# A change to a kernel

A Trainium2 kernel in raw Bass for eight cores. Each change is traced through the code before it is run; then its result is given, and at the end why.

## The inputs

From the reference program:

~~~python
kernel_name = 'mk_seq_preln_d1_jaxref_1024_931f25'
def setup_inputs(seed: int = 0):
    np.random.seed(seed)
    _w = jnp.asarray
    def _L0_attn_setup():
        import jax, jax.numpy as jnp
        import numpy as np
        from jax.scipy.linalg import solve_triangular
        B, T, D = (4, 8192, 1024)
        HEAD_DIM = 128
        CHUNK = 64
        key = jax.random.key(seed)
        ks = jax.random.split(key, 8)
        H = D // HEAD_DIM
        x = jax.random.normal(ks[0], (B, T, D), dtype=jnp.float32)
        W_write = jax.random.normal(ks[1], (D, D), dtype=jnp.float32) * 0.02
        W_gate = jax.random.normal(ks[2], (H, D), dtype=jnp.float32) * 0.02
        W_out = jax.random.normal(ks[3], (D, D), dtype=jnp.float32) * 0.02
        W_beta = jax.random.normal(ks[4], (H, D), dtype=jnp.float32) * 0.02
        W_alpha = jax.random.normal(ks[5], (H, D), dtype=jnp.float32) * 0.02
        u = jax.random.uniform(ks[6], (H,), dtype=jnp.float32)
        dt = jnp.exp(u * (jnp.log(jnp.float32(0.1)) - jnp.log(jnp.float32(0.001))) + jnp.log(jnp.float32(0.001)))
        dt_bias = dt + jnp.log(-jnp.expm1(-dt))
        A_log = jnp.log(jax.random.uniform(ks[7], (H,), dtype=jnp.float32, minval=0.001, maxval=16.0))
        return {'x': x, 'W_write': W_write, 'W_gate': W_gate, 'W_out': W_out, 'W_beta': W_beta, 'W_alpha': W_alpha, 'dt_bias': dt_bias, 'A_log': A_log}
    _L0_attn_in = _L0_attn_setup()
    def _L0_ffn_setup():
        import jax, jax.numpy as jnp
        import numpy as np
        NUM_EXPERTS = 4
        key = jax.random.key(seed)
        ks = jax.random.split(key, 8)
        B, L, H = (8, 2048, 1024)
        F = 4 * H
        s = 0.02
        x = jax.random.normal(ks[0], (B, L, H), dtype=jnp.float32)
        Wr = jax.random.normal(ks[1], (H, NUM_EXPERTS), dtype=jnp.float32) * s
        br = jnp.zeros((NUM_EXPERTS,), dtype=jnp.float32)
        We1 = jax.random.normal(ks[2], (NUM_EXPERTS, H, F), dtype=jnp.float32) * s
        be1 = jnp.zeros((NUM_EXPERTS, F), dtype=jnp.float32)
        We2 = jax.random.normal(ks[3], (NUM_EXPERTS, F, H), dtype=jnp.float32) * s
        be2 = jnp.zeros((NUM_EXPERTS, H), dtype=jnp.float32)
        return {'x': x, 'Wr': Wr, 'br': br, 'We1': We1, 'be1': be1, 'We2': We2, 'be2': be2}
    _L0_ffn_in = _L0_ffn_setup()
    _d = {
        "L0_attn_x": _L0_attn_in["x"],
        "L0_attn_W_write": _L0_attn_in["W_write"],
        "L0_attn_W_gate": _L0_attn_in["W_gate"],
        "L0_attn_W_out": _L0_attn_in["W_out"],
        "L0_attn_W_beta": _L0_attn_in["W_beta"],
        "L0_attn_W_alpha": _L0_attn_in["W_alpha"],
        "L0_attn_dt_bias": _L0_attn_in["dt_bias"],
        "L0_attn_A_log": _L0_attn_in["A_log"],
        "L0_ffn_Wr": _L0_ffn_in["Wr"],
        "L0_ffn_br": _L0_ffn_in["br"],
        "L0_ffn_We1": _L0_ffn_in["We1"],
        "L0_ffn_be1": _L0_ffn_in["be1"],
        "L0_ffn_We2": _L0_ffn_in["We2"],
        "L0_ffn_be2": _L0_ffn_in["be2"],
    }
    _x0 = _d["L0_attn_x"]
    _d["L0_attn_x"] = jax.random.normal(jax.random.fold_in(jax.random.key(seed), 1), (8, 2048, 1024), dtype=_x0.dtype)
    del _x0
    return _d
~~~

## The kernel

This version passes the check below. Parts that the changes do not touch are left out, as marked.

~~~python
from contextlib import ExitStack
import numpy as np
import concourse.bass as bass
import concourse.mybir as mybir
from concourse.bass_utils import run_bass_kernel_spmd
F32 = mybir.dt.float32
BF16 = mybir.dt.bfloat16
I32 = mybir.dt.int32
U16 = mybir.dt.uint16
AF = mybir.ActivationFunctionType
ALU = mybir.AluOpType
AX = mybir.AxisListType
D = 1024
H = 8
KC = 8
# ... lines 16 to 53 left out
def build_nc(T):
    NCH = T // 128
# ... lines 56 to 73 left out
    with ExitStack() as st:
        def sem(name):
            return st.enter_context(nc.semaphore(name))
        w1 = [st.enter_context(nc.sbuf_tensor("w1_%d" % i, [128, NE * 512], BF16)).ap() for i in range(8)]
# ... lines 78 to 84 stand in the diff
        pos = [0]
        def take(cols, dt=F32):
            a = pos[0]
            pos[0] = a + (cols * size[dt] + 3) // 4 * 4
            assert pos[0] <= ABYTES, pos[0]
            return views[dt][:, a // size[dt]: a // size[dt] + cols]
        def take3(a, b, dt=F32):
            return take(a * b, dt).rearrange("p (a b) -> p a b", a=a)
        identb = take(128, BF16)
# ... lines 94 to 99 left out
        h1T = take(NT * 512, BF16).rearrange("p (s f t) -> p s f t", s=NT, f=4)
        h1 = take3(2, 512, BF16)
        oh8 = take3(NT, 128, BF16)
        bes = take(1024, BF16)
        be2s, be1s = bes[0:8], bes[32:40, 0:512]
        b1c = take(2 * 4 * NT).rearrange("p (b f s) -> p b f s", b=2, f=4)
        yacc = take3(NT, 1024)
# ... lines 107 to 112 stand in the diff
        pre = take(2 * (NCH + 1) * 4).rearrange("p (a n e) -> p a n e", a=2, n=NCH + 1)
        cge = take3(4, NCH)
        padt, bast = take(4), take(4)
        slot = take3(NCH, 4)
        slt, slp = take(NCH), take(NCH)
        geb = take3(NCH, 20)
        sidf = take(NCH)
        rhs57 = take(NCH * 57, BF16).rearrange("p (n c s) -> p n c s", n=NCH, c=3)
# ... lines 121 to 126 left out
        upto, after, ones = take(128), take(128), take(128)
        masked = take(128, BF16)
# ... lines 129 to 133 left out
        xr = take3(2, 1040, BF16)
        xsh = take3(2, 1040, BF16)
        xre = take3(2, 1024)
        xT = take(2 * 1024, BF16).rearrange("p (b k i) -> p b k i", b=2, k=KC)
# ... lines 138 to 151 left out
        dtE = take3(H, 128)
        EM = take(H * 256).rearrange("p (h a i) -> p h a i", h=H, a=2)
        kk, qq, qe = take3(H, 128, BF16), take3(H, 128, BF16), take3(H, 128, BF16)
        ken, kdw = take3(2, 1024, BF16), take3(2, 1024, BF16)
        KQ = take(H * 256, BF16).rearrange("p (h a i) -> p h a i", h=H, a=2)
        qeT = take(2 * 1024, BF16).rearrange("p (b h i) -> p b h i", b=2, h=H)
# ... lines 158 to 164 stand in the diff
        Sb = take(2 * 1024, BF16).rearrange("p (b h i) -> p b h i", b=2, h=H)
        x2 = take(1024)
        x2n = take(1024, BF16)
        junk = take(1024, BF16)
        sb6 = take3(2, 6)
        q2, l2, nm2 = take(1), take(1), take(1)
# ... lines 171 to 177 stand in the diff
        pkb = [p.bitcast(BF16) for p in pk]
        filled = [sem("filled%d" % i) for i in range(8)]
        emptied = [sem("emptied%d" % i) for i in range(8)]
        unit = {}
        turns = [0] * 8
        step = {"all": 0}
        def place(ring, *name):
            b = step["all"] % 8
            step["all"] += 1
            unit[name] = (b, turns[b])
            turns[b] += 1
            return unit[name]
# ... lines 190 to 192 left out
        def is_out(*name):
            b, j = unit[name]
            return emptied[b], j + 1
# ... lines 196 to 207 left out
        a_xln, v_sta, v_nm2, a_x2n = sem("a_xln"), sem("v_sta"), sem("v_nm2"), sem("a_x2n")
        v_ln2, v_rt = sem("v_ln2"), sem("v_rt")
        v_oh, v_ei, v_op, v_idx, v_oh8 = sem("v_oh"), sem("v_ei"), sem("v_op"), sem("v_idx"), sem("v_oh8")
        a_set, a_rn, a_ln, a_gb, a_r2 = sem("a_set"), sem("a_rn"), sem("a_ln"), sem("a_gb"), sem("a_r2")
        a_ee = sem("a_ee")
        g_set, g_dec, g_sd, g_dt, g_kq, g_sb, g_xres = (sem("g_set"), sem("g_dec"), sem("g_sd"), sem("g_dt"), sem("g_kq"),
                                                 sem("g_sb"), sem("g_xres"))
        g_em, g_qe, g_ken, g_r1, g_kdw, g_sc = (sem("g_em"), sem("g_qe"), sem("g_ken"), sem("g_r1"),
# ... lines 216 to 218 left out
        def prog_sync(e):
# ... lines 220 to 225 left out
            e.dma_start(xr_d[0:1], Sb.rearrange("p b h i -> p (b h i)")[0:1, 0:1040].bitcast(U16)).then_inc(d_z, 16)
            for it in range(-2, NCH + 2):
# ... lines 228 to 240 left out
                if 2 <= c < NCH:
                    e.wait_ge(a_xln, c - 1)
                    e.dma_start(xb[:, c % 2], dr["x"][c * 128:(c + 1) * 128]).then_inc(d_x[c % 2], 16)
                if 0 <= o < NCH:
                    if o >= 2:
                        e.wait_ge(*is_out("OP", o - 2, 1))
                    e.dma_start(xre[:, o % 2], dr["x"][o * 128:(o + 1) * 128]).then_inc(d_re[o % 2], 16)
                if a < NCH:
                    e.wait_ge(a_xln, a + 1)
                    e.dma_start(xr_d[a * 128 + 1:a * 128 + 129], xr[:, a % 2].bitcast(U16)).then_inc(d_xr, 16)
# ... lines 251 to 260 left out
                if 0 <= o < NCH:
                    e.wait_ge(*is_out("OP", o, 0))
                    e.wait_ge(*is_out("OP", o, 1))
                    e.dma_start(x2_d[o * 128:(o + 1) * 128], x2).then_inc(d_x2, 16)
            e.wait_ge(v_idx, 1)
# ... lines 266 to 271 left out
        def kept(k):
            return 128 - 2 ** k if k >= 4 else 128
# ... lines 274 to 280 stand in the diff
                e.wait_ge(*is_out("Q", n, k - 1, g))
# ... lines 282 to 290 stand in the diff
                if 2 <= k:
                    e.wait_ge(*is_out("P", n, k - 1, g))
                rows = 96 if k == 6 else 128
                for i, h in enumerate(hs):
                    m = e.matmul(pk[b][:, i * 128:i * 128 + kept(k)], P(h)[0:rows], Q(h)[0:rows, 0:kept(k)],
                                 start=True, stop=True)
                m.then_inc(filled[b], 1)
            if k <= 5:
                b, j = place("n", "P", n, k, g)
                e.wait_ge(emptied[b], j)
# ... lines 301 to 317 stand in the diff
            for h in range(8):
                m = e.transpose(pkb[b][:, h * 128:(h + 1) * 128], src(h), identb)
            m.then_inc(filled[b], 1)
        def pe_state(e, name, n, g, lhs, rhs, lhs2=None, rhs2=None):
            b, j = place("s", name, n, g)
            e.wait_ge(emptied[b], j)
            for i in range(4):
                h = 4 * g + i
                m = e.matmul(pk[b][:, i * 128:(i + 1) * 128], lhs(h), rhs(h), start=True, stop=lhs2 is None)
                if lhs2 is not None:
                    m = e.matmul(pk[b][:, i * 128:(i + 1) * 128], lhs2(h), rhs2(h), start=False, stop=True)
            m.then_inc(filled[b], 1)
        def pe_wide(e, name, n, half, lhs, w):
            b, j = place("s", name, n, half)
            e.wait_ge(emptied[b], j)
            for k in range(KC):
                m = e.matmul(pk[b][:, :], lhs(k), w[k][:, half * 512:(half + 1) * 512],
                             start=(k == 0), stop=(k == KC - 1))
            m.then_inc(filled[b], 1)
        def pe_gram(e, n, hp):
            b, j = place("s", "GA", n, hp)
            e.wait_ge(emptied[b], j)
            for i in range(2):
                h = 2 * hp + i
# ... lines 342 to 347 stand in the diff
            for it in range(-2, NCH + 1):
                n, b_, d, a = it, it + 1, it - 1, it + 2
                okn, okb, okd, oka = 0 <= n < NCH, 0 <= b_ < NCH, 0 <= d < NCH, a < NCH
                dp, bp, ap = d % 2, b_ % 2, a % 2
# ... lines 352 to 362 stand in the diff
                    if b_ == 0:
                        e.wait_ge(d_c, 16 * 6)
                    e.wait_ge(g_dec, b_ + 1)
                    b, j = place("s", "DS", b_)
                    e.wait_ge(emptied[b], j)
                    e.matmul(pk[b][:, 0:8], upto, dcy[:, bp], start=True, stop=True)
                    e.matmul(pk[b][:, 8:16], after, dcy[:, bp], start=True, stop=True)
                    e.matmul(pk[b][:, 16:24], ones, dcy[:, bp], start=True, stop=True).then_inc(filled[b], 1)
# ... lines 371 to 389 stand in the diff
                    pe_state(e, "B", d, 0, lambda h: kdw[:, dp, h * 128:(h + 1) * 128], lambda h: uu[:, h])
# ... lines 391 to 424 stand in the diff
                    e.wait_ge(emptied[b], j)
# ... lines 426 to 439 stand in the diff
                    if d == 0:
# ... lines 441 to 456 stand in the diff
                if a == 1:
                    e.wait_ge(d_ww, 128)
                    pe_wide(e, "V", 0, 0, lambda k: xT[:, 0, k], ww)
                    pe_wide(e, "V", 0, 1, lambda k: xT[:, 0, k], ww)
# ... lines 461 to 467 stand in the diff
                    for hp in range(4):
# ... lines 469 to 475 stand in the diff
            pe_ffn(e, expert)
        def pe_expert(e, expert, s):
# ... lines 478 to 480 left out
        def pe_route(e):
            e.wait_ge(v_oh, 1)
            b, j = place("s", "RK", 0)
            e.wait_ge(emptied[b], j)
            e.matmul(pk[b][:, 0:64], beforeb, ohb.rearrange("p n e -> p (n e)"), start=True, stop=True)
            e.matmul(pk[b][:, 64:128], onesb, ohb.rearrange("p n e -> p (n e)"),
                     start=True, stop=True).then_inc(filled[b], 1)
# ... lines 488 to 493 left out
            e.wait_ge(emptied[b], j)
# ... lines 495 to 497 left out
            m.then_inc(filled[b], 1)
# ... lines 499 to 504 left out
        def pe_gathered(e, s):
            e.wait_ge(d_xg[s % NSTG], 16 * (s // NSTG + 1))
            b, j = place("f", "xs", s)
            e.wait_ge(emptied[b], j)
            for k in range(KC):
                m = e.transpose(pkb[b][:, k * 128:(k + 1) * 128], stage[:, s % NSTG, k * 128:(k + 1) * 128], identb)
            m.then_inc(filled[b], 1)
        def pe_ffn(e, expert):
            e.wait_ge(v_oh8, 1)
            for g in range(FG):
# ... lines 515 to 517 left out
                e.wait_ge(emptied[b], j)
# ... lines 519 to 521 left out
                m.then_inc(filled[b], 1)
                if g == 0:
                    pe_gathered(e, 0)
                for s in range(NT + 1):
                    if s < NT:
                        if g == 0:
                            if s + 1 < NT:
                                pe_gathered(e, s + 1)
                            e.wait_ge(*is_out("xs", s))
                        b, j = place("f", "h1", g, s)
                        e.wait_ge(emptied[b], j)
# ... lines 533 to 537 left out
                        m.then_inc(filled[b], 1)
                        give_back(e, first, x)
                    if s > 0:
                        t = s - 1
                        e.wait_ge(*is_out("h1", g, t))
                        b, j = place("f", "hT", g, t)
                        e.wait_ge(emptied[b], j)
# ... lines 545 to 547 left out
                        m.then_inc(filled[b], 1)
# ... lines 549 to 551 left out
                for s in range(NT):
                    e.wait_ge(*is_out("hT", g, s))
                    first = len(nc.allocations)
                    x = e.snap(expert[s].val).with_bounds(min_val=0, max_val=512 * (NE - 1))
                    for half in range(2):
                        hd = slice(half * 512, half * 512 + 512)
                        b, j = place("f", "y", g, s, half)
                        e.wait_ge(emptied[b], j)
# ... lines 560 to 564 left out
                        m.then_inc(filled[b], 1)
                    give_back(e, first, x)
        def act_out(e, dst, src, *name):
            b, j = unit[name]
            e.wait_ge(filled[b], j + 1)
            e.copy(dst, src(b)).then_inc(emptied[b], 1)
        def flat(b):
            return pk[b].rearrange("p (h i) -> p h i", i=128)
        def flatb(b):
            return pkb[b].rearrange("p (h i) -> p h i", i=128)
        def act_square(e, n, k):
# ... lines 576 to 582 stand in the diff
        def prog_scalar(e):
            e.wait_ge(d_up, 16)
            for it in range(-2, NCH + 2):
                n, b_, d, a = it, it + 1, it - 1, it + 2
                okn, okb, okd, oka = 0 <= n < NCH, 0 <= b_ < NCH, 0 <= d < NCH, a < NCH
                r = it - 2
# ... lines 589 to 599 stand in the diff
                    e.activation(ee[:, b_ % 3], pk[b][:, 0:24], AF.Exp).then_inc(emptied[b], 1)
                if oka:
# ... lines 602 to 605 left out
                    e.activation(xr[:, a % 2, 1024:1040].bitcast(F32), l9[:, a % 2, 0:8], AF.Exp, scale=-0.5,
                                 bias=up20).then_inc(a_rn, 1)
                if it == -2:
                    e.wait_ge(d_c, 16 * 6)
                    e.activation(nexpa, nexpa, AF.Exp).then_inc(a_set, 1)
# ... lines 611 to 631 stand in the diff
                    act_square(e, n, 4)
                if okb:
                    for hp in range(4 if b_ else 0):
                        e.wait_ge(*is_out("GA", b_ - 1, hp))
# ... lines 636 to 647 stand in the diff
                    e.drain()
# ... lines 649 to 654 stand in the diff
                        e.wait_ge(d_x2n, 16 * r)
                    e.activation(x2n, x2, AF.Identity, scale=st2[:, r % 2], bias=nm2).then_inc(a_x2n, 1)
                if oka:
# ... lines 658 to 660 left out
                if okn:
                    act_square(e, n, 6)
# ... lines 663 to 669 stand in the diff
                    if g == 0 and s + 1 < NT:
                        act_out(e, xsT[:, :, (s + 1) * 128:(s + 2) * 128], flatb, "xs", s + 1)
                    b, j = unit["h1", g, s]
                    e.wait_ge(filled[b], j + 1)
                    e.copy(h1[:, s % 2], pk[b]).then_inc(emptied[b], 1)
        def dve_norm_sums(v, a):
            x = xb[:, a % 2]
            v.wait_ge(d_x[a % 2], 16 * (a // 2 + 1))
            for h in range(H):
                v.bn_stats(s6[:, h], x[:, h * 128:(h + 1) * 128])
        def dve_norm(v, a):
# ... lines 681 to 693 left out
            v.scalar_tensor_tensor(dmv, dsq, 64.0, s6[:, :, 2::3], ALU.mult, ALU.add)
            v.drain()
            v.tensor_reduce(q[:, 0:8], dmv, AX.X, ALU.add)
            v.drain()
            v.tensor_scalar(q[:, 0:8], q[:, 0:8], r2, 1e-24, ALU.mult, ALU.max).then_inc(v_q9, 1)
        def dve_shift(v, a):
            m, s = mv[:, a % 2], sta[:, a]
# ... lines 701 to 715 stand in the diff
            v.tensor_copy(dst, src(b)).then_inc(emptied[b], 1)
        def dve_gram(v, n, hp):
            b, j = unit["GA", n, hp]
            v.wait_ge(filled[b], j + 1)
            hs = slice(2 * hp, 2 * hp + 2)
            v.tensor_tensor(PA[:, n % 2, hs].rearrange("p h a i -> p (h a i)"), pk[b],
                            EM[:, hs].rearrange("p h a i -> p (h a i)"), ALU.mult).then_inc(emptied[b], 1)
        def dve_x2(v, d, half):
            b, j = unit["OP", d, half]
            v.wait_ge(filled[b], j + 1)
            hd = slice(half * 512, half * 512 + 512)
            v.tensor_tensor(x2[:, hd], pk[b], xre[:, d % 2, hd], ALU.add).then_inc(emptied[b], 1)
        def dve_v(v, a, half):
            b, j = unit["V", a, half]
            v.wait_ge(filled[b], j + 1)
            v.tensor_tensor(vt[:, a % 3, half * 512:(half + 1) * 512].rearrange("p (h i) -> p h i", i=128), flat(b),
                            col(gb[:, a % 2, 8 + 4 * half:12 + 4 * half]), ALU.mult).then_inc(emptied[b], 1)
        def dve_ln2(v, d):
# ... lines 734 to 738 left out
            v.tensor_scalar(q2, mv[:, 2 + d % 2, 1:2], 1e-5, None, ALU.add).then_inc(v_ln2, 1)
        def dve_dot(v, r, k):
            v.scalar_tensor_tensor(junk, x2, 1.0, wr[:, k], ALU.mult, ALU.mult, accum_out=lgr[:, k:k + 1])
            v.drain()
# ... lines 743 to 746 left out
        def dve_logits(v, r):
# ... lines 748 to 750 left out
            v.scalar_tensor_tensor(lg[:, r, 1:4], lgr[:, 5:8], q, br[:, 1:4], ALU.mult, ALU.subtract).then_inc(v_rt, 1)
        def dve_router_set(v):
            v.wait_ge(d_wr, 16)
            v.tensor_tensor(wr[:, 1:4], wr[:, 1:4], wr[:, 0:1].broadcast_to([128, 3, 1024]), ALU.subtract)
            v.tensor_tensor(br[:, 1:4], br[:, 1:4], br[:, 0:1].broadcast_to([128, 3]), ALU.subtract)
            v.memset(lg, 0.0)
            v.wait_ge(d_bl, 32)
# ... lines 758 to 764 stand in the diff
            v.drain()
        def prog_vector(v):
            dve_norm_sums(v, 0)
            dve_norm(v, 0)
            for it in range(-2, NCH + 2):
                n, b_, d, a = it, it + 1, it - 1, it + 2
                okn, okb, okd, oka = 0 <= n < NCH, 0 <= b_ < NCH, 0 <= d < NCH, a < NCH
                r = it - 2
# ... lines 773 to 789 stand in the diff
                        if g == 0:
                            v.wait_ge(g_sd, d + 1)
# ... lines 792 to 805 stand in the diff
                    if a == 0:
                        v.wait_ge(d_c, 16 * 6)
                        v.wait_ge(a_set, 1)
                        v.tensor_scalar(nexpa, nexpa, -1.0, None, ALU.mult)
                    v.wait_ge(filled[b], j + 1)
                    v.tensor_tensor(w, pk[b][:, 0:24], bias24, ALU.add).then_inc(emptied[b], 1)
# ... lines 812 to 826 stand in the diff
                    v.scalar_tensor_tensor(nsp[:, a % 2, 0:16], w[:, 0:16], 0.0, lnu[:, a % 2, 0:16],
# ... lines 828 to 833 stand in the diff
                        v.wait_ge(d_x2, 16 * d)
# ... lines 835 to 847 stand in the diff
                if oka and a:
# ... lines 849 to 851 left out
                    dve_v(v, 0, 1)
# ... lines 853 to 859 stand in the diff
            for g in range(FG):
                b, j = unit["B1", g]
                v.wait_ge(filled[b], j + 1)
                v.tensor_copy(b1c[:, g % 2].rearrange("p f s -> p (f s)"), pk[b][:, 0:4 * NT]).then_inc(emptied[b], 1)
                v.drain()
                for s in range(NT):
                    b, j = unit["hT", g, s]
                    v.wait_ge(filled[b], j + 1)
# ... lines 868 to 870 left out
                    m.then_inc(emptied[b], 1)
                for s in range(NT):
                    if g == 0 and s % 4 == 0:
                        v.wait_ge(d_yg[s // 4], 16 * min(4, NT - s))
                    for half in range(2):
                        b, j = unit["y", g, s, half]
                        hd = slice(half * 512, half * 512 + 512)
                        v.wait_ge(filled[b], j + 1)
                        v.tensor_tensor(yacc[:, s, hd], pk[b], yacc[:, s, hd], ALU.add).then_inc(emptied[b], 1)
# ... lines 880 to 885 stand in the diff
            v.drain()
# ... lines 887 to 899 left out
            v.wait_ge(filled[b], j + 1)
# ... lines 901 to 931 left out
            v.tensor_tensor(slot, pk[b][:, 0:64].rearrange("p (n e) -> p n e", e=4), pre[:, cur, 0:NCH],
                            ALU.add).then_inc(emptied[b], 1)
# ... lines 934 to 956 left out
            v.wait_ge(filled[b], j + 1)
            v.tensor_copy(eft.rearrange("p a s -> p (a s)"), pk[b][:, 0:57]).then_inc(emptied[b], 1)
# ... lines 959 to 962 left out
            v.tensor_copy(gidx, ide[:, 1]).then_inc(v_idx, 1)
            v.tensor_scalar(oh8[0:40], col(ide[0:40, 0]), cols[0:40, 1:2], None, ALU.is_equal).then_inc(v_oh8, 1)
            v.tensor_add(ide[:, 2], ide[:, 1], ide[:, 2])
            v.drain()
            v.tensor_copy(sidx, ide[:, 2]).then_inc(v_oh8, 1)
        def pool_by_head(e, dst, src, s):
            return e.tensor_tensor(dst.rearrange("p (h i) -> p h i", i=128) if len(dst.shape) == 2 else dst,
                                   src.rearrange("p (h i) -> p h i", i=128), col(s), ALU.mult)
# ... lines 971 to 983 left out
        def prog_gpsimd(e):
            e.memset(S, 0.0)
            e.memset(Sb.rearrange("p b h i -> p (b h i)"), 0.0).then_inc(g_set, 1)
            e.dma_start(identb, dr["c_ident"]).then_inc(d_id, 16)
            e.dma_start(masked, dr["c_masked"]).then_inc(d_id, 16)
# ... lines 989 to 993 left out
            for it in range(-2, NCH + 1):
                n, b_, d, a = it, it + 1, it - 1, it + 2
                okn, okb, okd = 0 <= n < NCH, 0 <= b_ < NCH, 0 <= d < NCH
                bp = b_ % 2
# ... lines 998 to 1003 left out
                if okb:
                    e.wait_ge(v_dec, b_ + 1)
                    e.tensor_mul(dcy[:, bp], nsp[:, bp, 16:24], nexpa).then_inc(g_dec, 1)
# ... lines 1007 to 1009 left out
                if okb:
                    e.wait_ge(g_dec, b_ + 1)
                    if b_:
                        e.wait_ge(g_em, b_)
                    e.tensor_tensor(dtE, upto[:, None].broadcast_to([128, H, 128]), col(dcy[:, bp]),
                                    ALU.mult).then_inc(g_dt, 1)
                    if b_ == 0:
                        for k in range(KC):
                            e.dma_start(wo[k], dr["woT"][k * 128:(k + 1) * 128]).then_inc(d_wo, 16)
                    e.wait_ge(*is_out("DS", b_))
                    e.wait_ge(d_sh[bp], 16 * (b_ // 2 + 1))
                    s = scl[:, bp]
                    x, xs = xr[:, bp], xsh[:, bp]
                    rn, rs = x[:, 1024:1040].bitcast(F32), xs[:, 1024:1040].bitcast(F32)
                    e.tensor_mul(s[:, 0:8], gb[:, bp, 8:16], rs)
                    e.tensor_mul(s[:, 8:16], gb[:, bp, 0:8], rn).then_inc(g_sc, 1)
                    e.wait_ge(g_sc, 2 * b_ + 1)
                    e.tensor_mul(s[:, 16:24], s[:, 8:16], ee[:, b_ % 3, 0:8])
                    e.tensor_mul(s[:, 24:32], s[:, 0:8], ee[:, b_ % 3, 0:8])
                    e.tensor_mul(s[:, 32:40], s[:, 0:8], ee[:, b_ % 3, 8:16]).then_inc(g_sc, 1)
# ... lines 1030 to 1035 stand in the diff
                    e.tensor_copy(Sb[:, d % 2], S).then_inc(g_sb, 1)
                    e.wait_ge(d_re[d % 2], 16 * (d // 2 + 1))
                    e.wait_ge(v_sta, d + 1)
# ... lines 1039 to 1050 stand in the diff
                                    ALU.add).then_inc(g_r1, 1)
                    pool_by_head(e, kdw[:, bp], xs[:, 0:1024], s[:, 32:40]).then_inc(g_kdw, 1)
            e.wait_ge(*is_full("OP", NCH - 1, 1))
# ... lines 1054 to 1058 left out
            e.wait_ge(v_idx, 1)
            for s in range(NT):
                if s >= NSTG:
                    e.wait_ge(*is_full("xs", s - NSTG))
# ... lines 1063 to 1069 left out
            for s in range(NT - NSTG, NT):
                if s == 15:
                    e.wait_ge(*is_full("xs", NT - 1))
# ... lines 1073 to 1079 left out
            e.wait_ge(v_oh8, 2)
            for s in range(NT):
                e.wait_ge(*is_out("y", FG - 1, s, 0))
                e.wait_ge(*is_out("y", FG - 1, s, 1))
# ... lines 1084 to 1115 left out
~~~

## The check

Each version is built for the chip and then run in the instruction-level simulator with its race detector on. The run must end, and the outputs must be finite and agree with the reference within bounds. A version can fail by a data race, a semaphore race, a deadlock, NaN or inf, wrong values, a read of memory that it has not written, or a refusal by the build. The simulator fills memory that was never written with NaN and refuses most reads of bytes that still belong to an earlier tile. The race detector takes semaphore waits and drains, with what follows from them, as order. Queue order serves between TensorE's matmuls and transposes, except in the row-tile case below; on another engine it does not order a compute instruction's write after an earlier compute instruction's read, whatever the distance. It also counts as data races, when nothing orders them, two engines on one PSUM bank and 32-partition quadrant, reads included; two matmuls from different row tiles of one tiling mode into one bank and quadrant; and two Pool instructions in which different Q7 cores both read or both write the same 16 partitions, the cores being counted from each operand's start partition. A wait on an engine's compute instruction covers its earlier compute instructions. Most reads of SBUF or PSUM bytes last written under another tensor's name are refused, padding included.

## Change 1, to the kernel above

~~~diff
--- before.py
+++ after.py
@@ -78,7 +78,7 @@
         w2 = [st.enter_context(nc.sbuf_tensor("w2_%d" % i, [128, NE * 512], BF16)).ap() for i in range(8)]
         ww = [w2[k // 2][:, k % 2 * 1024:k % 2 * 1024 + 1024] for k in range(8)]
         wo = [w2[4 + k // 2][:, k % 2 * 1024:k % 2 * 1024 + 1024] for k in range(8)]
-        ABYTES = 147200 - 416
+        ABYTES = 147264
         arena = st.enter_context(nc.sbuf_tensor("arena", [128, ABYTES // 4], F32)).ap()
         views = {F32: arena, BF16: arena.bitcast(BF16), I32: arena.bitcast(I32)}
         size = {F32: 4, BF16: 2, I32: 4}
@@ -107,6 +107,7 @@
         stage = yacc.rearrange("p s d -> p (s d)").bitcast(BF16)[:, 30 * 1024: 38 * 1024].rearrange(
             "p (s d) -> p s d", s=NSTG)
         pos[0] = base
+        onesb = take(128, BF16)
         mx, eq = take(NCH), take3(NCH, 4)
         ohf, ohb = take3(NCH, 4), take3(NCH, 4, BF16)
         anyp = take3(2, NCH)
@@ -158,7 +159,7 @@
         PA = take(2 * H * 256, BF16).rearrange("p (b h a i) -> p b h a i", b=2, h=H, a=2)
         Q0, R1 = take3(H, 128, BF16), take3(H, 128, BF16)
         Pk = take(2 * 1024, BF16).rearrange("p (b h i) -> p b h i", b=2, h=H)
-        Qk = take(2 * 1024, BF16).rearrange("p (b h i) -> p b h i", b=2, h=H)
+        Qk = take(3 * 1024, BF16).rearrange("p (b h i) -> p b h i", b=3, h=H)
         Rk = take(2 * 1024, BF16).rearrange("p (b h i) -> p b h i", b=2, h=H)
         WT, uu, oT = take3(H, 128, BF16), take3(H, 128, BF16), take3(H, 128, BF16)
         S, Sd = take3(H, 128), take3(H, 128)
@@ -171,7 +172,7 @@
         st2 = take3(2, 1)
         lgr = take(8)
         iota = take(128)
-        beforeb, onesb = take(128, BF16), take(128, BF16)
+        beforeb = take(128, BF16)
         be_f = take(160)
         be_h, be_l = take(160, BF16), take(160, BF16)
         pk = [st.enter_context(nc.psum_tensor("bank%d" % i, [128, 512], F32)).ap() for i in range(8)]
@@ -274,7 +275,7 @@
         def pe_square(e, n, k, g):
             p = (k - 1) % 2
             hs = range(4 * g, 4 * g + 4)
-            w, low = kept(k - 1), 128 - kept(k - 1)
+            w = kept(k - 1)
             if k == 1:
                 e.wait_ge(*is_out("Q0", n))
             else:
@@ -282,9 +283,7 @@
             def P(h):
                 return PA[:, n % 2, h, 0] if k == 1 else Pk[:, p, h]
             def Q(h):
-                return Q0[:, h] if k == 1 else Qk[:, p, h]
-            def R(h):
-                return R1[:, h] if k == 2 else Rk[:, n % 2, h]
+                return Q0[:, h] if k == 1 else Qk[:, (k - 1) % 3, h]
             if k <= 6:
                 b, j = place("n", "Q", n, k, g)
                 e.wait_ge(emptied[b], j)
@@ -301,17 +300,22 @@
                 for i, h in enumerate(hs):
                     m = e.matmul(pk[b][0:w, i * 128:(i + 1) * 128], Q(h)[:, 0:w], P(h), start=True, stop=True)
                 m.then_inc(filled[b], 1)
-            if k >= 2:
-                if k == 2:
-                    e.wait_ge(g_r1, n + 1)
-                else:
-                    e.wait_ge(*is_out("R", n, k - 1, g))
-                b, j = place("n", "R", n, k, g)
-                e.wait_ge(emptied[b], j)
-                for i, h in enumerate(hs):
-                    m = e.matmul(pk[b][0:w, i * 128 + low:(i + 1) * 128], Q(h)[:, 0:w], R(h)[:, low:],
-                                 start=True, stop=True)
-                m.then_inc(filled[b], 1)
+        def pe_inverse(e, n, k, g):
+            w, low = kept(k - 1), 128 - kept(k - 1)
+            def R(h):
+                return R1[:, h] if k == 2 else Rk[:, n % 2, h]
+            e.wait_ge(*is_out("Q", n, k - 1, g))
+            if k == 2:
+                e.wait_ge(g_r1, n + 1)
+            else:
+                e.wait_ge(*is_out("R", n, k - 1, g))
+            b, j = place("n", "R", n, k, g)
+            e.wait_ge(emptied[b], j)
+            for i in range(4):
+                h = 4 * g + i
+                m = e.matmul(pk[b][0:w, i * 128 + low:(i + 1) * 128], Qk[:, (k - 1) % 3, h, 0:w], R(h)[:, low:],
+                             start=True, stop=True)
+            m.then_inc(filled[b], 1)
         def pe_transposes(e, name, n, src):
             b, j = place("s", name, n)
             e.wait_ge(emptied[b], j)
@@ -342,6 +346,12 @@
                 m = e.matmul(pk[b][:, i * 256:(i + 1) * 256], KQ[:, h, 0], KQ[:, h].rearrange("p a i -> p (a i)"),
                              start=True, stop=True)
             m.then_inc(filled[b], 1)
+        def pe_decay(e, n, g):
+            b, j = place("s", "E", n, g)
+            e.wait_ge(emptied[b], j)
+            e.matmul(pk[b][:, :], after, dtE[:, 4 * g:4 * g + 4].rearrange("p h i -> p (h i)"), start=True, stop=False)
+            e.matmul(flat(b), identb, masked[:, None].broadcast_to([128, 4, 128]),
+                     start=False, stop=True).then_inc(filled[b], 1)
         def prog_tensor(e):
             e.wait_ge(g_set, 1)
             e.wait_ge(d_id, 48)
@@ -352,11 +362,8 @@
                 if okn:
                     pe_square(e, n, 1, 0)
                 if okd:
-                    e.wait_ge(g_ken, d + 1)
-                    e.wait_ge(*is_out("R", d, 7, 0))
-                    pe_state(e, "WT", d, 0, lambda h: ken[:, dp, h * 128:(h + 1) * 128], lambda h: Rk[:, dp, h])
-                    e.wait_ge(*is_out("R", d, 7, 1))
-                    pe_state(e, "WT", d, 1, lambda h: ken[:, dp, h * 128:(h + 1) * 128], lambda h: Rk[:, dp, h])
+                    pe_inverse(e, d, 7, 0)
+                    pe_inverse(e, d, 7, 1)
                 if okn:
                     pe_square(e, n, 1, 1)
                 if okb:
@@ -371,19 +378,38 @@
                 if okn:
                     pe_square(e, n, 2, 0)
                 if okd:
+                    e.wait_ge(g_ken, d + 1)
+                    e.wait_ge(*is_out("R", d, 7, 0))
+                    pe_state(e, "WT", d, 0, lambda h: ken[:, dp, h * 128:(h + 1) * 128], lambda h: Rk[:, dp, h])
+                    e.wait_ge(*is_out("R", d, 7, 1))
+                    pe_state(e, "WT", d, 1, lambda h: ken[:, dp, h * 128:(h + 1) * 128], lambda h: Rk[:, dp, h])
+                if okn:
+                    pe_square(e, n, 2, 1)
+                if okn:
+                    pe_square(e, n, 3, 0)
+                    pe_inverse(e, n, 2, 0)
+                if okd:
                     e.wait_ge(*is_out("WT", d, 0))
                     if d:
                         e.wait_ge(g_sb, d)
                     pe_state(e, "U", d, 0, lambda h: Rk[:, dp, h], lambda h: vt[:, d % 3, h * 128:(h + 1) * 128],
                              lambda h: WT[:, h], lambda h: Sb[:, 1 - dp, h])
                 if okn:
-                    pe_square(e, n, 2, 1)
+                    pe_square(e, n, 3, 1)
+                    pe_inverse(e, n, 2, 1)
                 if okd:
                     e.wait_ge(*is_out("WT", d, 1))
                     pe_state(e, "U", d, 1, lambda h: Rk[:, dp, h], lambda h: vt[:, d % 3, h * 128:(h + 1) * 128],
                              lambda h: WT[:, h], lambda h: Sb[:, 1 - dp, h])
-                if okn:
-                    pe_square(e, n, 3, 0)
+                if oka:
+                    e.wait_ge(a_xln, a + 1)
+                    pe_transposes(e, "xT", a, lambda h: xr[:, ap, h * 128:(h + 1) * 128])
+                if okn:
+                    pe_square(e, n, 4, 0)
+                    pe_inverse(e, n, 3, 0)
+                if okb:
+                    e.wait_ge(g_dt, b_ + 1)
+                    pe_decay(e, b_, 0)
                 if okd:
                     e.wait_ge(g_kdw, d + 1)
                     e.wait_ge(*is_out("U", d, 0))
@@ -391,34 +417,10 @@
                     e.wait_ge(*is_out("U", d, 1))
                     pe_state(e, "B", d, 1, lambda h: kdw[:, dp, h * 128:(h + 1) * 128], lambda h: uu[:, h])
                 if okn:
-                    pe_square(e, n, 3, 1)
-                if okd:
-                    e.wait_ge(*is_out("QE", d))
-                    pe_state(e, "OT", d, 0, lambda h: Sb[:, 1 - dp, h], lambda h: qeT[:, dp, h],
-                             lambda h: uu[:, h], lambda h: PA[:, dp, h, 1])
-                if oka:
-                    e.wait_ge(a_xln, a + 1)
-                    pe_transposes(e, "xT", a, lambda h: xr[:, ap, h * 128:(h + 1) * 128])
-                if okn:
-                    pe_square(e, n, 4, 0)
-                if okb:
-                    e.wait_ge(g_dt, b_ + 1)
-                    b, j = place("s", "E", b_, 0)
-                    e.wait_ge(emptied[b], j)
-                    e.matmul(pk[b][:, :], after, dtE[:, 0:4].rearrange("p h i -> p (h i)"), start=True, stop=False)
-                    e.matmul(flat(b), identb, masked[:, None].broadcast_to([128, 4, 128]),
-                             start=False, stop=True).then_inc(filled[b], 1)
-                if okd:
-                    pe_state(e, "OT", d, 1, lambda h: Sb[:, 1 - dp, h], lambda h: qeT[:, dp, h],
-                             lambda h: uu[:, h], lambda h: PA[:, dp, h, 1])
-                if okn:
                     pe_square(e, n, 4, 1)
-                if okb:
-                    b, j = place("s", "E", b_, 1)
-                    e.wait_ge(emptied[b], j)
-                    e.matmul(pk[b][:, :], after, dtE[:, 4:8].rearrange("p h i -> p (h i)"), start=True, stop=False)
-                    e.matmul(flat(b), identb, masked[:, None].broadcast_to([128, 4, 128]),
-                             start=False, stop=True).then_inc(filled[b], 1)
+                    pe_inverse(e, n, 3, 1)
+                if okb:
+                    pe_decay(e, b_, 1)
                 if oka:
                     e.wait_ge(*is_out("xT", a))
                     b, j = place("s", "G", a)
@@ -426,14 +428,31 @@
                     for k in range(KC):
                         m = e.matmul(pk[b][:, 0:24], xT[:, ap, k], wg[:, k], start=(k == 0), stop=(k == KC - 1))
                     m.then_inc(filled[b], 1)
+                if okd:
+                    e.wait_ge(*is_out("QE", d))
+                    pe_state(e, "OT", d, 0, lambda h: Sb[:, 1 - dp, h], lambda h: qeT[:, dp, h],
+                             lambda h: uu[:, h], lambda h: PA[:, dp, h, 1])
                 if okn:
                     pe_square(e, n, 5, 0)
+                    pe_inverse(e, n, 4, 0)
                 if okb:
                     e.wait_ge(g_kq, b_ + 1)
                     pe_transposes(e, "K", b_, lambda h: kk[:, h])
                     pe_transposes(e, "QT", b_, lambda h: qq[:, h])
                 if okn:
                     pe_square(e, n, 5, 1)
+                    pe_inverse(e, n, 4, 1)
+                if okd:
+                    pe_state(e, "OT", d, 1, lambda h: Sb[:, 1 - dp, h], lambda h: qeT[:, dp, h],
+                             lambda h: uu[:, h], lambda h: PA[:, dp, h, 1])
+                if okn:
+                    pe_square(e, n, 6, 0)
+                    pe_inverse(e, n, 5, 0)
+                if okb:
+                    e.wait_ge(*is_out("K", b_))
+                    e.wait_ge(*is_out("QT", b_))
+                    pe_gram(e, b_, 0)
+                    pe_gram(e, b_, 1)
                 if okd:
                     e.wait_ge(*is_out("OT", d, 0))
                     e.wait_ge(*is_out("OT", d, 1))
@@ -441,16 +460,8 @@
                         e.wait_ge(d_wo, 128)
                     pe_wide(e, "OP", d, 0, lambda k: oT[:, k], wo)
                 if okn:
-                    pe_square(e, n, 6, 0)
-                if okb:
-                    e.wait_ge(*is_out("K", b_))
-                    e.wait_ge(*is_out("QT", b_))
-                    pe_gram(e, b_, 0)
-                    pe_gram(e, b_, 1)
-                if okd:
-                    pe_wide(e, "OP", d, 1, lambda k: oT[:, k], wo)
-                if okn:
                     pe_square(e, n, 6, 1)
+                    pe_inverse(e, n, 5, 1)
                 if okb:
                     pe_gram(e, b_, 2)
                     pe_gram(e, b_, 3)
@@ -461,7 +472,9 @@
                 if oka and a:
                     pe_wide(e, "V", a, 0, lambda k: xT[:, ap, k], ww)
                 if okn:
-                    pe_square(e, n, 7, 0)
+                    pe_inverse(e, n, 6, 0)
+                if okd:
+                    pe_wide(e, "OP", d, 1, lambda k: oT[:, k], wo)
                 if okb:
                     e.wait_ge(g_qe, b_ + 1)
                     pe_transposes(e, "QE", b_, lambda h: qe[:, h])
@@ -469,7 +482,7 @@
                         e.wait_ge(*is_out("GA", b_, hp))
                     pe_transposes(e, "Q0", b_, lambda h: PA[:, bp, h, 0])
                 if okn:
-                    pe_square(e, n, 7, 1)
+                    pe_inverse(e, n, 6, 1)
                 if oka and a:
                     pe_wide(e, "V", a, 1, lambda k: xT[:, ap, k], ww)
             expert = pe_route(e)
@@ -576,7 +589,7 @@
             for g in range(2):
                 hs = slice(4 * g, 4 * g + 4)
                 if k <= 6:
-                    act_out(e, Qk[:, k % 2, hs, 0:kept(k)], lambda b: flat(b)[:, :, 0:kept(k)], "Q", n, k, g)
+                    act_out(e, Qk[:, k % 3, hs, 0:kept(k)], lambda b: flat(b)[:, :, 0:kept(k)], "Q", n, k, g)
                 if k <= 5:
                     rows = 96 if k == 5 else 128
                     act_out(e, Pk[0:rows, k % 2, hs], lambda b: flat(b)[0:rows], "P", n, k, g)
@@ -589,11 +602,6 @@
                 okr = 0 <= r < NCH
                 if okn:
                     act_square(e, n, 1)
-                if okd:
-                    for g in range(2):
-                        b, j = unit["WT", d, g]
-                        e.wait_ge(filled[b], j + 1)
-                        e.mul(WT[:, 4 * g:4 * g + 4], flat(b), -1.0).then_inc(emptied[b], 1)
                 if okb:
                     b, j = unit["DS", b_]
                     e.wait_ge(filled[b], j + 1)
@@ -611,21 +619,24 @@
                 if okn:
                     act_square(e, n, 2)
                 if okd:
-                    act_out(e, uu[:, 0:4], flat, "U", d, 0)
-                    act_out(e, uu[:, 4:8], flat, "U", d, 1)
+                    for g in range(2):
+                        b, j = unit["WT", d, g]
+                        e.wait_ge(filled[b], j + 1)
+                        e.mul(WT[:, 4 * g:4 * g + 4], flat(b), -1.0).then_inc(emptied[b], 1)
                 if oka:
                     e.wait_ge(v_sta, a + 1)
                     e.activation(xr[:, a % 2, 0:1024], xb[:, a % 2], AF.Identity, scale=sta[:, a, 0:1],
                                  bias=sta[:, a, 2:3]).then_inc(a_xln, 1)
                 if okn:
                     act_square(e, n, 3)
+                if okd:
+                    act_out(e, uu[:, 0:4], flat, "U", d, 0)
+                    act_out(e, uu[:, 4:8], flat, "U", d, 1)
                 if okr:
                     e.wait_ge(v_ln2, r + 1)
                     e.activation(l2, q2, AF.Ln)
                     e.drain()
                     e.activation(st2[:, r % 2], l2, AF.Exp, scale=-0.5).then_inc(a_r2, 1)
-                if okd:
-                    act_out(e, oT[:, 0:4], flat, "OT", d, 0)
                 if oka:
                     act_out(e, xT[:, a % 2], flatb, "xT", a)
                 if okn:
@@ -636,12 +647,12 @@
                     b, j = unit["E", b_, 0]
                     e.wait_ge(filled[b], j + 1)
                     e.activation(EM[:, 0:4, 1], flat(b), AF.Exp).then_inc(emptied[b], 1)
-                if okd:
-                    act_out(e, oT[:, 4:8], flat, "OT", d, 1)
                 if okb:
                     b, j = unit["E", b_, 1]
                     e.wait_ge(filled[b], j + 1)
                     e.activation(EM[:, 4:8, 1], flat(b), AF.Exp).then_inc(emptied[b], 1)
+                if okd:
+                    act_out(e, oT[:, 0:4], flat, "OT", d, 0)
                 if oka:
                     e.wait_ge(v_z, a + 1)
                     e.activation(ex[:, a % 2], ex[:, a % 2], AF.Exp, scale=-1.0)
@@ -649,6 +660,8 @@
                     e.activation(lnu[:, a % 2], ex[:, a % 2], AF.Ln, bias=1.0).then_inc(a_ln, 1)
                 if okn:
                     act_square(e, n, 5)
+                if okd:
+                    act_out(e, oT[:, 4:8], flat, "OT", d, 1)
                 if okr:
                     e.wait_ge(v_nm2, r + 1)
                     if r:
@@ -663,7 +676,7 @@
                 if okb:
                     act_out(e, qeT[:, b_ % 2], flatb, "QE", b_)
                     act_out(e, Q0, flatb, "Q0", b_)
-            e.wait_ge(v_idx, 1)
+            e.wait_ge(v_oh8, 2)
             act_out(e, xsT[:, :, 0:128], flatb, "xs", 0)
             for g in range(FG):
                 for s in range(NT):
@@ -701,15 +714,14 @@
             v.wait_ge(a_rn, a + 1)
             v.tensor_scalar(s[:, 1:2], s[:, 0:1], 1.0, None, ALU.add)
             v.tensor_scalar(s[:, 2:3], m[:, 0:1], s[:, 0:1], -1.0, ALU.mult, ALU.mult).then_inc(v_sta, 1)
-        def dve_r(v, n, k):
-            for g in range(2):
-                hs = slice(4 * g, 4 * g + 4)
-                b, j = unit["R", n, k, g]
-                v.wait_ge(filled[b], j + 1)
-                w, low = kept(k - 1), 128 - kept(k - 1)
-                prev = R1[:, hs] if k == 2 else Rk[:, n % 2, hs]
-                v.tensor_tensor(Rk[0:w, n % 2, hs, low:], flat(b)[0:w, :, low:], prev[0:w, :, low:],
-                                ALU.add).then_inc(emptied[b], 1)
+        def dve_r(v, n, k, g):
+            hs = slice(4 * g, 4 * g + 4)
+            b, j = unit["R", n, k, g]
+            v.wait_ge(filled[b], j + 1)
+            w, low = kept(k - 1), 128 - kept(k - 1)
+            prev = R1[:, hs] if k == 2 else Rk[:, n % 2, hs]
+            v.tensor_tensor(Rk[0:w, n % 2, hs, low:], flat(b)[0:w, :, low:], prev[0:w, :, low:],
+                            ALU.add).then_inc(emptied[b], 1)
         def dve_out(v, dst, src, *name):
             b, j = unit[name]
             v.wait_ge(filled[b], j + 1)
@@ -758,7 +770,6 @@
             v.tensor_copy(be_h, be_f)
             v.wait_ge(d_rc, 32)
             v.tensor_scalar(beforeb, iota, cols[:, 0:1], None, ALU.is_gt)
-            v.memset(onesb, 1.0)
             v.drain()
             v.tensor_reduce(csum[:, 1:4], wr[:, 1:4], AX.X, ALU.add)
             v.tensor_tensor(be_l, be_f, be_h, ALU.subtract).then_inc(v_be, 1)
@@ -773,17 +784,24 @@
                 okr = 0 <= r < NCH
                 if it == 1:
                     dve_router_set(v)
+                if okd:
+                    dve_r(v, d, 7, 0)
+                    dve_r(v, d, 7, 1)
                 if okr:
                     v.drain()
                     dve_ln2(v, r)
-                if okn:
-                    dve_r(v, n, 2)
                 if oka:
                     dve_shift(v, a)
                 if okr:
                     dve_dot(v, r, 1)
-                if okn:
-                    dve_r(v, n, 3)
+                    dve_dot(v, r, 2)
+                if okn:
+                    dve_r(v, n, 2, 0)
+                    dve_r(v, n, 2, 1)
+                if a + 1 < NCH:
+                    dve_norm_sums(v, a + 1)
+                if okn:
+                    dve_r(v, n, 3, 0)
                 if okd:
                     for g in range(2):
                         b, j = unit["B", d, g]
@@ -792,14 +810,8 @@
                         v.wait_ge(filled[b], j + 1)
                         v.tensor_tensor(S[:, 4 * g:4 * g + 4], flat(b), Sd[:, 4 * g:4 * g + 4],
                                         ALU.add).then_inc(emptied[b], 1)
-                if a + 1 < NCH:
-                    dve_norm_sums(v, a + 1)
-                if okr:
-                    dve_dot(v, r, 2)
-                if okn:
-                    dve_r(v, n, 4)
-                if okr:
-                    dve_dot(v, r, 3)
+                if okn:
+                    dve_r(v, n, 3, 1)
                 if oka:
                     b, j = unit["G", a]
                     w = w32[:, a % 2]
@@ -812,15 +824,18 @@
                     v.drain()
                     v.scalar_tensor_tensor(ex[:, a % 2], w, -1.0, w, ALU.mult, ALU.max).then_inc(v_z, 1)
                 if okr:
+                    dve_dot(v, r, 3)
                     dve_shift2(v, r)
                     dve_logits(v, r)
                 if a + 1 < NCH:
                     dve_norm(v, a + 1)
                 if okn:
-                    dve_r(v, n, 5)
+                    dve_r(v, n, 4, 0)
                 if okb:
                     dve_out(v, KQ[:, :, 0], flatb, "K", b_)
                     dve_out(v, KQ[:, :, 1], flatb, "QT", b_)
+                if okn:
+                    dve_r(v, n, 4, 1)
                 if oka:
                     w = w32[:, a % 2]
                     v.wait_ge(a_ln, a + 1)
@@ -828,6 +843,12 @@
                                            ALU.min, ALU.subtract).then_inc(v_g, 1)
                     v.scalar_tensor_tensor(nsp[:, a % 2, 16:24], w[:, 16:24], 0.0, lnu[:, a % 2, 16:24],
                                            ALU.max, ALU.add).then_inc(v_dec, 1)
+                if okn:
+                    dve_r(v, n, 5, 0)
+                if okb:
+                    v.wait_ge(g_em, b_ + 1)
+                    dve_gram(v, b_, 0)
+                    dve_gram(v, b_, 1)
                 if okd:
                     v.wait_ge(g_xres, d + 1)
                     if d:
@@ -835,13 +856,7 @@
                         v.wait_ge(a_x2n, d)
                     dve_x2(v, d, 0)
                 if okn:
-                    dve_r(v, n, 6)
-                if okb:
-                    v.wait_ge(g_em, b_ + 1)
-                    dve_gram(v, b_, 0)
-                    dve_gram(v, b_, 1)
-                if okd:
-                    dve_x2(v, d, 1)
+                    dve_r(v, n, 5, 1)
                 if okb:
                     dve_gram(v, b_, 2)
                     dve_gram(v, b_, 3)
@@ -853,7 +868,11 @@
                 if oka and a:
                     dve_v(v, a, 0)
                 if okn:
-                    dve_r(v, n, 7)
+                    dve_r(v, n, 6, 0)
+                if okd:
+                    dve_x2(v, d, 1)
+                if okn:
+                    dve_r(v, n, 6, 1)
                 if oka and a:
                     dve_v(v, a, 1)
             dve_route(v)
@@ -880,6 +899,7 @@
         def dve_route(v):
             v.wait_ge(g_sb, NCH)
             v.drain()
+            v.memset(onesb, 1.0)
             v.tensor_reduce(mx, lg, AX.X, ALU.min)
             v.drain()
             v.tensor_tensor(eq, lg, col(mx, 4), ALU.is_le)
@@ -1030,6 +1050,13 @@
                     pool_by_head(e, kk, xs[:, 0:1024], s[:, 0:8])
                     pool_by_head(e, qq, x[:, 0:1024], s[:, 8:16]).then_inc(g_kq, 1)
                     e.wait_ge(g_sc, 2 * b_ + 2)
+                if okb:
+                    e.wait_ge(*is_out("E", b_, 0))
+                    e.wait_ge(*is_out("E", b_, 1))
+                    e.tensor_tensor(EM[:, :, 0], identb[:, None].broadcast_to([128, H, 128]), EM[:, :, 1],
+                                    ALU.subtract).then_inc(g_em, 1)
+                    pool_by_head(e, qe, x[:, 0:1024], s[:, 16:24]).then_inc(g_qe, 1)
+                    pool_by_head(e, ken[:, bp], xs[:, 0:1024], s[:, 24:32]).then_inc(g_ken, 1)
                 if okd:
                     e.wait_ge(*is_out("B", d, 0))
                     e.wait_ge(*is_out("B", d, 1))
@@ -1039,12 +1066,6 @@
                     e.tensor_scalar(xre[:, d % 2], xre[:, d % 2], sta[:, d, 1:2], sta[:, d, 2:3],
                                     ALU.mult, ALU.add).then_inc(g_xres, 1)
                 if okb:
-                    e.wait_ge(*is_out("E", b_, 0))
-                    e.wait_ge(*is_out("E", b_, 1))
-                    e.tensor_tensor(EM[:, :, 0], identb[:, None].broadcast_to([128, H, 128]), EM[:, :, 1],
-                                    ALU.subtract).then_inc(g_em, 1)
-                    pool_by_head(e, qe, x[:, 0:1024], s[:, 16:24]).then_inc(g_qe, 1)
-                    pool_by_head(e, ken[:, bp], xs[:, 0:1024], s[:, 24:32]).then_inc(g_ken, 1)
                     for hp in range(4):
                         e.wait_ge(*is_out("GA", b_, hp))
                     e.tensor_tensor(R1, PA[:, bp, :, 0], identb[:, None].broadcast_to([128, H, 128]),
~~~

### Trace

1. Hunks in order.
 - `ABYTES` 146784 to 147264.
 - `onesb` moves to the routing overlay at `base`.
 - `Qk` goes from 2 to 3 slots.
 - `pe_square` loses its R matmuls; `pe_inverse` issues them; `pe_decay` factors out E.
 - The tensor program is reordered: R7 of chunk d crosses into the next iteration; WT, U, xT, OT and OP move.
 - Scalar: `k % 3`; WT, U and OT outputs move; the final wait becomes `v_oh8` 2.
 - Vector: `dve_r` per half and reordered; `dve_dot`, `dve_norm_sums`, grams and `dve_x2` move; `memset(onesb)` moves into `dve_route`.
 - Pool: EM, `qe` and `ken` move ahead of the B waits.

2. Space. `Qk` adds 2048 bytes, the tail loses 256, and the bound rises 480. Many `take` lines are left out, so the attention total cannot be formed. The FFN side can be sized partly: NT = 19 (57 = 3·19), yacc 77824, xsT 38912, h1T 19456, oh8 4864, h1 and bes 2048 each, b1c 608, together 145760. With a base of 1024 that gives exactly 146784, so the old bound may well come from the FFN layout and leave attention slack. If NE is 4, the weights take 65536 and the arena ends at 212800 of about 208 KiB. Nothing printed shows a refusal.

3. Does a third `Qk` slot protect Q(k-3)? `act_out(e, Qk[:, k % 3, hs, ...` for Q4 writes slot 1 over Q1. Q1's readers are square 2 and inverse 2. The order is square(3,0), inverse(2,0), square(3,1), inverse(2,1), then square(4,0). Matmuls complete in order, so Q4's `filled` implies inverse(2,0) is done. Q6 (slot 0) displaces Q3, whose last reader inverse(4,g) precedes square(6,0). Across chunks, Q1 displaces Q4 (inverse 5, earlier iteration), Q2 displaces Q5 (inverse 6, earlier iteration), and Q3 displaces Q6, read by inverse(7,d) at the head of the iteration. Every slot is free in time.

4. Are the operands of `pe_inverse` ready? It waits for `is_out("Q", n, k - 1, g)` and R of k-1, or `g_r1`. For k = 7, w = 64 and low = 64; Q6 wrote columns 0:64, all that is read. `Rk` uses `d % 2` because the argument is d. In-place `dve_r` at k+1 is ordered by its `filled`, since the matmul waited for R k. R1 for b_ = n+1 is overwritten only after `GA` b_ is out, and the vector engine issues those after R2 of n.

5. WT, ken and Sb. d and b_ share parity, so Pool's `ken[:, bp]` overwrites what WT(d) reads, now without the B waits in front. Pool still waits for `is_out("E", b_, 0)` and 1. On the tensor queue E0 follows WT0 and WT1, so E0 filled means WT has read. `qe` is covered the same way, by the earlier QE. `kdw` is still written after the B waits. `Sb[:, d % 2]` was last read by U and OT of d-1, which precede B(d).

6. Other parity-sharing buffers.
 - OT(d) reads `PA[:, dp, h, 1]`; GA(b_) rewrites that slot. OT1 is issued before square(6,0) and `pe_gram(e, b_, 0)`, so GA's fill orders it.
 - `qeT[bp]` follows QE(b_), which is after OT1.
 - `vt[a % 3]` equals slot d % 3; V(a,0) is after U1(d).
 - `oT` for d+1 comes after OP(d,1).

7. Vector write after read: `dve_dot(v, r, 3)` reads x2 and `dve_x2` later writes it. `dve_dot` ends its multiply with `v.drain()`, and `a_x2n`/`d_x2` cover the other readers. Dots 1 and 2 are now adjacent on `junk`; the same drain separates them. `dve_norm_sums` writes `s6` after waits that follow the last `dve_norm`.

8. Can the eight-bank ring lock? Middle-trip placements:
 - Q10 P10 R70 R71 Q11 P11 DS Q20 P20 WT0 WT1 Q21 P21.
 - Q30 P30 R20 U0 Q31 P31 R21 U1 xT Q40 P40 R30 E0 B0 B1 Q41 P41 R31 E1 G OT0.
 - Q50 P50 R40 K QT Q51 P51 R41 OT1 Q60 R50 GA0 GA1 OP0 Q61 R51 GA2 GA3 V0 R60 OP1 QE Q0 R61 V1.

 The unit eight earlier is needed each time: Q21 needs R71 (first vector work); Q31 needs WT0 (scalar, after Q21/P21, which are already placed); R30 needs U0 (after Q31, P31); G needs E0 (after Q41, P41); R41 needs Q50 (scalar after OT0 and `v_z`, which follows G); GA3 needs Q60; Q0 needs Q61; the next R70 needs R60 and R71 needs OP1. Each consumer's predecessors are already placed, so no cycle closes.

9. Cross-engine waits. Vector gram waits `g_em`, which Pool now gives before it waits for B; B is emptied earlier on the vector queue. `dve_x2` waits `g_xres`, given after B and before Pool's GA waits, and GA2/GA3 follow x2(0) without being needed by `g_xres`. `a_x2n` needs OT1, issued before GA. No loop appears.

10. Ends. it = -1 has only b_ = 0, and V for chunk 0. it = 0 has n = 0 without d; its R1 came at it = -1. it = 16 has only d = 15: R7, WT, U, B, OT, OP, matching the scalar and vector orders, and unit names exist since the tensor program places R7 under `"R", d, 7, g`.

11. `onesb`. The memset comes after `v.wait_ge(g_sb, NCH)` and a drain, where attention users of the base region that can be seen are finished; `RK` reads it after `v_oh`, which covers the memset. xsT writes overlaying the routing area now wait `v_oh8` ≥ 2, the last vector increment, after the final routing reads. No earlier printed reader of `onesb` exists. Vector waits for nothing from that scalar write before giving 2, so no hang.

12. Forecast. The riskiest new access is Pool's early `ken[:, bp]` write, closed by `e.wait_ge(*is_out("E", b_, 0))` with E behind WT on the tensor queue. The unseen arena total is the residual risk. A pass is expected.

Verdict before the run: it passes the check (chance of passing: 84 in 100).

### Result

The version passed the check. It also gave the right result on a Trainium2 chip.

## Why change 1 passed

A near version failed with a data race:

~~~text
RaceCondition: Single-core race (core 0)
WRITE(arena) without proper synchronization with prior op READ(arena) which is DVE instruction #961, but this WRITE is only synchronized with DVE instructions through #959.
Prior Instruction I-19909 : DVE TensorCopy out=[dt.int32@arena_set+147:[[36816, 128], [1, 19]]] in=[dt.float32@arena_set+2686:[[36816, 128], [1, 19]]]  update:S[v_oh8]++1
Current Instruction I-22797 : ACT TensorCopy out=[dt.bfloat16@arena_set+512:[[73632, 128], [2432, 8], [1, 128]]] in=[dt.bfloat16@bank3_set:[[1024, 128], [1, 1024]]]  update:S[emptied3]++1
~~~

From that version to this one:

~~~diff
--- before.py
+++ after.py
@@ -677,5 +677,5 @@
                     act_out(e, qeT[:, b_ % 2], flatb, "QE", b_)
                     act_out(e, Q0, flatb, "Q0", b_)
-            e.wait_ge(v_idx, 1)
+            e.wait_ge(v_oh8, 2)
             act_out(e, xsT[:, :, 0:128], flatb, "xs", 0)
             for g in range(FG):
~~~

The change could most easily have broken at the handover of the routing scratch to `xsT`. Taking `onesb` at `base` moves each later buffer of that overlay by 256 bytes. The near version, with `e.wait_ge(v_idx, 1)`, shows the danger.

The message's reader, `I-19909`, is `v.tensor_copy(sidx, ide[:, 2]).then_inc(v_oh8, 1)`: it reads 19 words from word 2686, bytes 10744 to 10820. The writer, `I-22797`, is the scalar copy of `"xs", 0`: it starts at byte 1024 with a 4864-byte step, so its third slice covers 10752 to 11008. They share bytes 10752 to 10820.

`v_idx` is raised by the earlier copy into `gidx`, before the add and the final copy, so its count cannot cover that read. `e.wait_ge(v_oh8, 2)` waits for the second increment, which that very copy carries. By the check's stated rule, a wait on an engine's compute instruction covers its earlier compute instructions too.

If `ide` follows `onesb` in the overlay (its line is left out), the old read ended at 10564, short of this slice; that likely protected the passing kernel under the old wait. That placement is inferred, not run.

The trace in hindsight. The forecast was right. Step 11 decided it: `xsT` writes "now wait `v_oh8` ≥ 2", after the final routing reads, though it computed no overlap.

False: step 8, "G needs E0": recounting the list, the unit eight before G is R30; E0 stands before OT0. Step 8 again, "R41 needs Q50": it is OT0. Both earlier units have their consumers' inputs placed, so its conclusion stands. Step 10, "it = -1 has only b_ = 0, and V for chunk 0": a = 1 also places xT, G and V for chunk 1.

Step 2 rests on left-out `take` lines and on NE being 4; the pass settles that the build accepts the space, and that the ring does not lock.

To carry over. When a buffer is moved into a region that a later phase overwrites, recompute in bytes where the shifted neighbours land against the first overwrite, and check that its wait counts the last read of each, not just an earlier result.
